# A change to a kernel

A Trainium2 kernel in Tile. Each change is traced through the code before it is run; then its result is given, and at the end why.

## The inputs

From the reference program:

~~~python
kernel_name = 'mk_adj_preln_d2_adj_128_8f1b4a'
~~~

The reference program's inputs, by name, type and shape:

~~~text
x: float32 [16, 1024, 128]
adj: float32 [1024, 1024]
L0_gnn_weight: float32 [128, 128]
L0_gnn_bias: float32 [128]
L1_gnn_w3_w: float32 [128, 256]
L1_gnn_w3_b: float32 [128]
L1_gnn_u3_w: float32 [128, 128]
L1_gnn_u3_b: float32 [128]
L1_gnn_w4_w: float32 [128, 256]
L1_gnn_w4_b: float32 [128]
L1_gnn_w5_w: float32 [128, 256]
L1_gnn_w5_b: float32 [128]
L1_gnn_u5_w: float32 [128, 128]
L1_gnn_u5_b: float32 [128]
~~~

## The kernel

This version passes the check below.

~~~python
from contextlib import ExitStack
import concourse.bass as bass
import concourse.tile as tile
from concourse import mybir
from concourse._compat import with_exitstack
from concourse.masks import make_identity
F32 = mybir.dt.float32
AF = mybir.ActivationFunctionType
ALU = mybir.AluOpType
PSUM = bass.MemoryType.PSUM
P = 128
HALF = 512
BLK = 256
STEPS = 5
EPS = 1e-5
SQ = 32
NSQ = P // SQ
W3A, W3B, W4A, W4B, W5A, W5B, U3, U5, WG = range(9)
B3, B4, B5, BU3, BU5 = range(5)
EARLY = (
    ("=p3", "p3"),
    ("=p2", "p2"),
    ("a3", "q3", "+", "q4"),
    ("a9", "p3", "+", "a3"),
    ("a10", "p2", "-", "a3"),
    ("a1", "q1", "-", "q3"),
    ("a7", "p3", "-", "a1"),
    ("a2", "q1", "+", "q2"),
    ("a8", "p2", "+", "a2"),
    ("a4", "q1", "+", "q4"),
    ("=q4", "q4"),
    ("a13", "p4", "+", "a9"),
)
LATE = (
    ("a6 a5", "p23", "+", "q23"),
    ("a15", "p1", "+", "a8"),
    ("a18", "p4", "+", "a15"),
    ("a16", "a18", "-", "a2"),
    ("a17", "a16", "+", "a1"),
    ("=p1", "p1"),
    ("=p4", "p4"),
    ("a19", "q4", "+", "a18"),
    ("a14", "p1", "-", "a7"),
    ("a11", "q2", "+", "a3"),
    ("a12", "a13", "+", "a10"),
)
FORM = {a: i for i, a in enumerate(" ".join(f[0] for f in EARLY + LATE).split())}
PRODUCTS = (
    ("T", "=p3", 1, 0),
    ("U", "=p2", 1, 1),
    ("V", "a9", 2, 0),
    ("W", "a10", 2, 1),
    ("X", "a3", 3, 0),
    ("R", "a7", 1, 0),
    ("S", "a8", 1, 1),
    ("D1", "a4", 4, 0),
    ("D2", "=q4", 4, 0),
    ("O", "a13", 3, 0),
    ("Y", "a1", 1, 0),
    ("Z", "a2", 1, 1),
    ("M", "a5", 2, 0),
    ("N", "a6", 2, 1),
    ("J", "a16", 4, 0),
    ("K", "a17", 1, 0),
    ("L", "a18", 1, 1),
    ("A1", "=p1", 3, 0),
    ("A2", "=p4", 3, 0),
    ("F", "a19", 4, 0),
    ("H", "a14", 1, 0),
    ("I", "a15", 1, 1),
    ("E", "a11", 2, 0),
    ("G", "=q4", 2, 1),
    ("B", "a12", 1, 0),
    ("C", "=p4", 1, 1),
)
RIGHT = {p[0]: i for i, p in enumerate(PRODUCTS)}
OPENS = {"T": 1, "V": 2, "X": 3, "D1": 4, "J": 4, "F": 4}
RIGHT_SUMS = (
    ("N", "R24", "-", "R14"),
    ("Z", "R21", "-", "R24"),
    ("T", "R31", "-", "R34"),
    ("B", "R32", "+", "R33"),
    ("G", "R44", "-", "R34"),
    ("S", "N", "-", "R21"),
    ("t0", "R13", "+", "R14"),
    ("J", "R12", "+", "t0"),
    ("t1", "R23", "+", "R24"),
    ("K", "J", "-", "t1"),
    ("H", "t1", "-", "t0"),
    ("t2", "R31", "+", "R33"),
    ("R", "H", "-", "t2"),
    ("Y", "R", "-", "R12"),
    ("t3", "R12", "+", "R32"),
    ("M", "t3", "-", "R42"),
    ("t4", "K", "+", "B"),
    ("W", "t4", "-", "R22"),
    ("O", "R42", "-", "t4"),
    ("U", "W", "+", "R21"),
    ("X", "W", "m", "R34"),
    ("V", "O", "-", "R34"),
    ("A2", "R41", "-", "O"),
    ("F", "O", "+", "R43"),
    ("L", "t1", "-", "F"),
    ("I", "R14", "-", "L"),
    ("t5", "t1", "-", "R44"),
    ("C", "R43", "-", "t5"),
    ("t6", "R11", "+", "S"),
    ("D1", "t6", "-", "R"),
    ("D2", "A2", "-", "D1"),
)
SINGLES = (("A1", 0, 0), ("E", 1, 1))
ANY, BLOCK, HOLD = range(3)
FREE = (7, 10, 17, 24)
PLAIN = ((0, 0), (1, 1), (0, 1), (1, 0))
UNITS = ((1, 0), (1, 1), (0, 0), (0, 1))
@with_exitstack
def tile_two_gnn_layers(
    ctx: ExitStack,
    tc: tile.TileContext,
    x: bass.AP,
    adjT: bass.AP,
    weights: bass.AP,
    biases: bass.AP,
    gbias: bass.AP,
    out: bass.AP,
):
    nc = tc.nc
    pin = tc.keep_in_program_order
    B, N, D = x.shape
    NC = N // P
    NH = N // HALF
    CH = HALF // P
    NB = N // BLK
    SB = BLK // P
    pairs = B // 2
    const = ctx.enter_context(tc.tile_pool(name="const", bufs=1))
    pre = ctx.enter_context(tc.tile_pool(name="pre", bufs=4))
    nat = ctx.enter_context(tc.tile_pool(name="nat", bufs=4))
    flip = ctx.enter_context(tc.tile_pool(name="flip", bufs=2))
    tr = ctx.enter_context(tc.tile_pool(name="tr", bufs=6))
    agg = ctx.enter_context(tc.tile_pool(name="agg", bufs=1))
    work = ctx.enter_context(tc.tile_pool(name="work", bufs=4))
    small = ctx.enter_context(tc.tile_pool(name="small", bufs=2))
    dram = ctx.enter_context(tc.tile_pool(name="dram", bufs=1, space=bass.MemoryType.DRAM))
    ps_m = ctx.enter_context(tc.tile_pool(name="ps_m", bufs=1, space=PSUM))
    ps_g = ctx.enter_context(tc.tile_pool(name="ps_g", bufs=4, space=PSUM))
    def dma(out, in_):
        pin(nc.sync.dma_start(out=out, in_=in_))
    def by_slots(ap):
        return ap.rearrange("(p c) d -> p c d", c=NC)
    def load_x(b, parts=1):
        xt = pre.tile([P, NC, D], F32, tag="xt", name=f"xt_{b}")
        for k in range(parts):
            cs = bass.ts(k, NC // parts)
            dma(xt[:, cs], by_slots(x[b])[:, cs])
        return xt
    right_op = const.tile([P, len(PRODUCTS), SB, BLK], F32, tag="right", name="right_op")
    forms = const.tile([P, len(FORM), SB, D], F32, tag="forms", name="forms")
    raw = [[None] * NH for _ in range(NB)]
    def load_adj(i, g):
        if g == 0:
            t = nat.tile([P, N], F32, tag="hN", name=f"raw_{i}")
        else:
            first = len(FORM) - (NB - i) * 2 * SB
            t = forms[:, first : first + 2 * SB].rearrange("p s j d -> p (s j d)")
        raw[i][g] = t.rearrange("p (c n) -> p c n", c=SB)
        parts = SB if (i, g) == (0, 0) else 1
        for k in range(parts):
            cs = bass.ts(k, SB // parts)
            dma(raw[i][g][:, cs], adjT[:, bass.ts(i, SB), bass.ts(g, HALF)][:, cs])
    xts = {0: load_x(0, 2)}
    load_adj(0, 0)
    xts[1] = load_x(1)
    for g in range(NH):
        for i in range(NB):
            if (i, g) != (0, 0):
                load_adj(i, g)
    for b in range(2, 4):
        xts[b] = load_x(b)
    for name, i, j in SINGLES:
        dma(right_op[:, RIGHT[name]], adjT[:, bass.ts(i, SB), bass.ts(j, BLK)])
    gb = const.tile([P, D], F32, tag="gb", name="gb")
    dma(gb, gbias.to_broadcast([P, D]))
    w_sb = const.tile([P, 9, D], F32, tag="w", name="w_sb")
    dma(w_sb, weights)
    b_sb = const.tile([P, 5], F32, tag="b", name="b_sb")
    dma(b_sb, biases)
    mhalf = const.tile([P, NC], F32, tag="mhalf", name="mhalf")
    pin(nc.gpsimd.memset(mhalf, -0.5))
    ident = const.tile([P, P], F32, tag="ident", name="ident")
    make_identity(nc, ident)
    between = {}
    def adj_sums(first, last):
        def operand(name):
            if name in RIGHT:
                return right_op[:, RIGHT[name]]
            if name in between:
                return between[name]
            i, j = int(name[1]) - 1, int(name[2]) - 1
            return raw[i][j // 2][:, :, bass.ts(j % 2, BLK)]
        for dst, a, op, b in RIGHT_SUMS[first:last]:
            if dst not in RIGHT:
                tag = "rz"[len(between) % 2]
                t = work.tile([P, HALF], F32, tag=tag, name=f"between_{dst}")
                between[dst] = t.rearrange("p (c n) -> p c n", c=SB)
            o = operand(dst)
            if op == "+":
                pin(nc.vector.tensor_add(o, operand(a), operand(b)))
            elif op == "-":
                pin(nc.vector.tensor_sub(o, operand(a), operand(b)))
            else:
                pin(
                    nc.vector.scalar_tensor_tensor(
                        o, operand(a), -1.0, operand(b), ALU.mult, ALU.subtract
                    )
                )
    bsum = const.tile([P, 3], F32, tag="bsum", name="bsum")
    def weight_sums():
        for wa, wb in ((W3A, W3B), (W4A, W4B), (W5A, W5B)):
            pin(nc.vector.tensor_add(w_sb[:, wa, :], w_sb[:, wa, :], w_sb[:, wb, :]))
        pin(nc.vector.tensor_sub(w_sb[:, W3A, :], w_sb[:, W3A, :], w_sb[:, W4A, :]))
        for i, (ba, bb) in enumerate(((B3, BU3), (B4, BU3), (B5, BU5))):
            pin(nc.vector.tensor_add(bsum[:, i : i + 1], b_sb[:, ba : ba + 1], b_sb[:, bb : bb + 1]))
    def normalize(dst, src, nm, then, in_halves=False):
        stats, mv, ve, rstd, nmr = {}, {}, {}, {}, {}
        every, first, second = range(NC), range(CH), range(CH, NC)
        def statistics(i, cs):
            if i not in stats:
                stats[i] = small.tile([P, NC, 6], F32, tag="stats", name=f"stats_{nm}{i}")
            for c in cs:
                pin(nc.vector.bn_stats(stats[i][:, c, :], src[i][:, c, :]))
        def scales(i, cs=every):
            if i not in mv:
                mv[i] = small.tile([P, NC, 2], F32, tag="mv", name=f"mv_{nm}{i}")
                ve[i] = small.tile([P, NC], F32, tag="ve", name=f"ve_{nm}{i}")
                rstd[i] = small.tile([P, NC], F32, tag="rstd", name=f"rstd_{nm}{i}")
                nmr[i] = small.tile([P, NC], F32, tag="nmr", name=f"nmr_{nm}{i}")
            for c in cs:
                pin(nc.vector.bn_aggr(mv[i][:, c, :], stats[i][:, c, :]))
            part = slice(cs[0], cs[-1] + 1)
            pin(nc.vector.tensor_scalar_add(ve[i][:, part], mv[i][:, part, 1], EPS))
            pin(nc.gpsimd.tensor_tensor(rstd[i][:, part], ve[i][:, part], mhalf[:, part], ALU.pow))
        def shift(i, cs=every):
            part = slice(cs[0], cs[-1] + 1)
            pin(
                nc.vector.scalar_tensor_tensor(
                    nmr[i][:, part], mv[i][:, part, 0], -1.0, rstd[i][:, part], ALU.mult, ALU.mult
                )
            )
        def relu(i, cs=every):
            for c in cs:
                pin(
                    nc.scalar.activation(
                        dst[i][:, :, c, :],
                        src[i][:, c, :].rearrange("p (a e) -> p a e", e=SQ),
                        AF.Relu,
                        bias=nmr[i][:, c : c + 1],
                        scale=rstd[i][:, c : c + 1],
                    )
                )
        yield ANY
        if in_halves:
            for cs in (first, second):
                statistics(0, cs)
                scales(0, cs)
            shift(0, first)
            relu(0, first)
            statistics(1, first)
            shift(0, second)
            relu(0, second)
            statistics(1, second)
            scales(1)
            shift(1)
            relu(1)
            return
        statistics(0, first)
        yield ANY
        statistics(0, second)
        yield ANY
        scales(0)
        yield ANY
        statistics(1, first)
        yield ANY
        shift(0)
        relu(0, first)
        statistics(1, second)
        yield ANY
        relu(0, second)
        scales(1)
        then(0)
        yield ANY
        shift(1)
        relu(1, first)
        yield ANY
        relu(1, second)
        then(1)
    def make_forms(hN, which):
        def operand(name):
            names = name.split()
            if names[0] in FORM:
                f = forms[:, FORM[names[0]] : FORM[names[0]] + len(names)]
                return f.rearrange("p i s (a e) -> p a (i s) e", e=SQ)
            h, first, last = hN["pq".index(name[0])], int(name[1]), int(name[-1])
            return h[:, :, (first - 1) * SB : last * SB, :]
        def piece(form):
            def run():
                o = operand(form[0])
                if len(form) == 2:
                    pin(nc.scalar.copy(o, operand(form[1])))
                elif form[2] == "+":
                    pin(nc.vector.tensor_add(o, operand(form[1]), operand(form[3])))
                else:
                    pin(nc.vector.tensor_sub(o, operand(form[1]), operand(form[3])))
            return run
        return [piece(f) for f in which]
    def aggregate(hN, nm, place, spare=False):
        banks = {}
        late = make_forms(hN, LATE)
        def halves(bank):
            return banks[bank].rearrange("p (h n) -> p h n", h=2)
        def multiply(k):
            name, form, bank, half = PRODUCTS[k]
            opens = OPENS.get(name)
            if opens:
                if spare and opens < 3:
                    banks[bank] = ps_g.tile([P, HALF], F32, tag="pg", name=f"b{name}_{nm}")
                else:
                    banks[bank] = ps_m.tile([P, HALF], F32, tag=f"b{bank}", name=f"b{name}_{nm}")
            for c in range(SB):
                pin(
                    nc.tensor.matmul(
                        halves(bank)[:, half],
                        forms[:, FORM[form], c, :],
                        right_op[:, RIGHT[name], c, :],
                        start=bool(opens) and c == 0,
                        stop=c == SB - 1,
                        skip_group_check=True,
                    )
                )
        def pair_of(bank, name):
            t = agg.tile([P, 2, BLK], F32, tag="tap", name=f"{name}_{nm}", bufs=4)
            pin(nc.scalar.copy(t, halves(bank)))
            return t
        def one_of(bank, name, tag=None):
            t = agg.tile([P, BLK], F32, tag=tag or name, name=f"{name}_{nm}")
            pin(nc.scalar.copy(t, halves(bank)[:, 0]))
            return t
        def scratch(name):
            return agg.tile([P, BLK], F32, tag=name, name=f"{name}_{nm}")
        def add(o, a, b):
            pin(nc.vector.tensor_add(o, a, b))
        def sub(o, a, b):
            pin(nc.vector.tensor_sub(o, a, b))
        def both(t):
            return t.unsqueeze(1).to_broadcast([P, 2, BLK])
        mT, m, v = [], {}, {}
        def blocks(i):
            return mT[i].rearrange("p (j n) -> p j n", j=NB)
        def outputs():
            for i in range(2):
                mT.append(agg.tile([P, N], F32, tag="mT", name=f"mT_{nm}_{i}", bufs=2))
                for j in range(NB):
                    m["PQ"[i] + str(j + 1)] = blocks(i)[:, j]
                m["PQ"[i]] = mT[i].rearrange("p (g h n) -> p g h n", g=2, h=2)[:, :, 1, :]
        def follow(n):
            if n == 2:
                v["tu"] = pair_of(1, "tu")
            elif n == 4:
                v["vw"] = pair_of(2, "vw")
            elif n == 5:
                v["x"] = one_of(3, "x")
            elif n == 6:
                outputs()
                v["c"] = scratch("c")
                add(v["c"], v["vw"][:, 0], v["vw"][:, 1])
            elif n == 7:
                v["rs"] = pair_of(1, "rs")
                add(m["P1"], v["tu"][:, 0], v["tu"][:, 1])
                sub(m["P1"], m["P1"], v["c"])
            elif n == 10:
                v["g"] = one_of(3, "g")
            elif n == 9:
                v["d"] = one_of(4, "d", "j")
            elif n == 11:
                sub(m["Q1"], v["d"], v["rs"][:, 0])
                sub(m["Q1"], m["Q1"], v["rs"][:, 1])
            elif n == 12:
                v["yz"] = pair_of(1, "yz")
                v["o"] = scratch("o")
                sub(v["o"], v["g"], v["c"])
            elif n == 14:
                v["mn"] = pair_of(2, "mn")
                add(m["Q"], v["yz"], both(v["x"]))
            elif n == 15:
                v["j"] = one_of(4, "j")
            elif n == 16:
                v["f"] = scratch("f")
                add(v["f"], v["mn"][:, 0], v["mn"][:, 1])
                sub(v["f"], v["f"], v["x"])
            elif n == 17:
                v["kl"] = pair_of(1, "kl")
                add(m["Q1"], m["Q1"], v["f"])
                sub(m["P3"], v["j"], v["o"])
            elif n == 19:
                add(m["Q3"], v["kl"][:, 0], v["kl"][:, 1])
                sub(m["Q3"], m["Q3"], v["j"])
            elif n == 20:
                sub(m["Q3"], m["Q3"], v["f"])
                add(m["P1"], halves(3)[:, 0], m["P1"])
            elif n == 22:
                v["hi"] = pair_of(1, "hi")
                add(m["Q3"], halves(4)[:, 0], m["Q3"])
            elif n == 24:
                sub(m["P3"], m["P3"], v["hi"][:, 0])
                sub(m["P3"], m["P3"], v["hi"][:, 1])
            elif n == 25:
                sub(m["Q"], halves(2), m["Q"])
            elif n == 26:
                add(m["P"], halves(1), both(v["o"]))
        for k in range(len(PRODUCTS)):
            multiply(k)
            follow(k + 1)
            if k < len(late):
                late[k]()
            place(k + 1)
        return mT
    def aggregate_plainly(hN, nm, place):
        mT = [agg.tile([P, N], F32, tag="mT", name=f"mT_{nm}_{i}", bufs=2) for i in range(2)]
        k = 0
        for g in range(NH):
            for i in range(2):
                bank = ps_g.tile([P, HALF], F32, tag="pg", name=f"pq_{nm}_{i}_{g}")
                for c in range(NC):
                    pin(
                        nc.tensor.matmul(
                            bank,
                            hN[i][:, c, :],
                            raw[c // SB][g][:, c % SB],
                            start=c == 0,
                            stop=c == NC - 1,
                        )
                    )
                    if c == CH - 1:
                        k += 1
                        place(k)
                pin(nc.scalar.copy(mT[i][:, bass.ts(g, HALF)], bank))
                k += 1
                place(k)
        return mT
    def scratch_for(kind, nm):
        scratch = dram.tile([P, N], F32, tag=f"{kind}_{nm}", name=f"{kind}_{nm}")
        return scratch, scratch.rearrange("(a y) (k f) -> k y a f", a=NSQ, k=NSQ)
    def by_blocks(hN, k):
        return hN[bass.ts(k, SQ)].rearrange("y a j e -> y a (j e)")
    def natural_tile(nm, tag="hN"):
        return nat.tile([P, NSQ, NC, SQ], F32, tag=tag, name=f"{tag}_{nm}")
    def squares_of_half(sq, g):
        return sq[:, :, bass.ts(g, CH), :].rearrange("p k j e -> p j k e")
    def transposed_half(hT, g):
        return hT[:, bass.ts(g, HALF)].rearrange("p (j k e) -> p j k e", j=CH, k=NSQ)
    def natural_from(hT, nm):
        stored = {}
        for i in (1, 0):
            sq = flip.tile([P, NSQ, NC, SQ], F32, tag="sq", name=f"sq_{nm}_{i}")
            for g in range(NH):
                pin(nc.vector.transpose(squares_of_half(sq, g), transposed_half(hT[i], g)))
            scratch, stored[i] = scratch_for("fn", f"{nm}_{i}")
            dma(scratch, sq.rearrange("p k j e -> p (k j e)"))
        hN = {}
        for i in (1, 0):
            hN[i] = natural_tile(f"{nm}_{i}")
            for k in range(NSQ):
                dma(by_blocks(hN[i], k), stored[i][k])
        return [hN[0], hN[1]]
    def transposed_from(scratch, nm):
        sq = flip.tile([P, NSQ, NC, SQ], F32, tag="sq", name=f"sqt_{nm}")
        dma(sq.rearrange("p k j e -> p (k j e)"), scratch)
        hT = tr.tile([P, N], F32, tag="hT", name=f"hT_{nm}")
        def squares(g):
            return lambda: pin(nc.vector.transpose(transposed_half(hT, g), squares_of_half(sq, g)))
        return hT, [squares(g) for g in range(NH)]
    parked = {}
    bias_of = {}
    x1s = {}
    begun = set()
    fixed = {}
    todo = []
    background = {"gen": None, "kind": None}
    def proceed():
        background["kind"] = next(background["gen"], None)
    def put(k, *pieces):
        fixed.setdefault(k, []).extend(pieces)
    def place(k):
        for piece in fixed.pop(k, ()):
            piece()
        if k in FREE or k in ("r1", "r3", "z2"):
            if todo and k in (10, 17, 24, "z2"):
                todo.pop(0)()
            elif background["kind"] == ANY:
                proceed()
    def prelude(pair, kept=None):
        both = (2 * pair, 2 * pair + 1)
        for b in both:
            if b not in xts:
                xts[b] = load_x(b)
        xt = [xts.pop(b) for b in both]
        yield ANY
        yield ANY
        while pair % 2 == 0 and pair > 2 and pair - 2 not in begun:
            yield HOLD
        h0 = [natural_tile(f"a{b}", "hP") for b in both]
        if kept is not None:
            slots = [h.rearrange("p a j e -> p (a j e)").rearrange("p (j d) -> p j d", d=D) for h in h0]
            h0 = [s.rearrange("p j (a e) -> p a j e", e=SQ) for s in slots]
        def add_bias(i):
            for c in range(NC):
                pin(nc.gpsimd.tensor_add(xt[i][:, c, :], xt[i][:, c, :], gb))
        if kept is not None:
            bias_of[pair] = lambda: [add_bias(i) for i in range(2)]
        then = add_bias if kept is None else lambda i: None
        yield from normalize(h0, xt, f"a{pair}", then, in_halves=pair == 0)
        background["h"] = h0
        yield BLOCK
        if kept is not None:
            aT = aggregate_plainly(slots, f"a{pair}", place)
        else:
            aT = aggregate(h0, f"a{pair}", background["place"], spare=True)
        for i, g in PLAIN:
            yield ANY
            pt = ps_g.tile([P, CH, D], F32, tag="pg", name=f"po_{both[i]}_{g}")
            for j in range(CH):
                pin(
                    nc.tensor.matmul(
                        pt[:, j, :],
                        aT[i][:, bass.ts(g * CH + j, P)],
                        w_sb[:, WG, :],
                        start=True,
                        stop=True,
                    )
                )
            half = xt[i][:, bass.ts(g, CH), :]
            pin(nc.vector.tensor_add(half, pt, half))
        for i, b in enumerate(both):
            x1s[b] = dram.tile([P, NC, D], F32, tag=f"x1d_{b}", name=f"x1d_{b}")
        hN = [natural_tile(f"b{b}", "hP") for b in both]
        parked[pair] = []
        def park(i):
            scratch, blocks = scratch_for("ft", f"{both[i]}")
            for k in range(NSQ):
                dma(blocks[k], by_blocks(hN[i], k))
            dma(x1s[both[i]], xt[i])
            parked[pair].append((scratch, blocks))
        yield from normalize(hN, xt, f"b{pair}", park)
        if kept is not None:
            kept[pair] = hN
    def preludes(first):
        for pair in range(first, pairs):
            yield from prelude(pair)
    def gates(mT, hT, nm):
        def view(t, u):
            return t[u[0]][:, bass.ts(u[1], HALF)]
        def add(bank, w, moving, start, stop):
            pin(
                nc.tensor.matmul(
                    bank, w_sb[:, w, :], moving, start=start, stop=stop, skip_group_check=True
                )
            )
        banks, rh, z = {}, {}, {}
        for k, u in enumerate(UNITS):
            tag = f"{nm}_{u[0]}{u[1]}"
            pg = ps_g.tile([P, HALF], F32, tag="pg", name=f"pr_{tag}")
            add(pg, W4A, view(mT, u), True, False)
            add(pg, U3, view(hT, u), False, True)
            r = work.tile([P, HALF], F32, tag="r", name=f"r_{tag}")
            pin(nc.scalar.activation(r, pg, AF.Sigmoid, bias=bsum[:, 1:2]))
            pin(nc.vector.tensor_mul(r, r, view(hT, u)))
            banks[u], rh[u] = pg, r
            place(f"r{k}")
        for k, u in enumerate(UNITS):
            add(banks[u], W3A, view(mT, u), False, True)
            t = work.tile([P, HALF], F32, tag="z", name=f"z_{nm}_{u[0]}{u[1]}")
            pin(nc.scalar.activation(t, banks[u], AF.Sigmoid, bias=bsum[:, 0:1]))
            z[u] = t
            place(f"z{k}")
        for u in UNITS:
            tag = f"{nm}_{u[0]}{u[1]}"
            pg = ps_g.tile([P, HALF], F32, tag="pg", name=f"pv_{tag}")
            add(pg, W5A, view(mT, u), True, False)
            add(pg, U5, rh[u], False, True)
            hv = work.tile([P, HALF], F32, tag="hv", name=f"hv_{tag}", bufs=3)
            pin(nc.scalar.activation(hv, pg, AF.Tanh, bias=bsum[:, 2:3]))
            h = view(hT, u)
            pin(nc.vector.tensor_sub(hv, hv, h))
            pin(nc.vector.tensor_mul(hv, hv, z[u]))
            pin(nc.vector.tensor_add(h, h, hv))
    state = {}
    def begin(i, pair, hN):
        state[i] = {"pair": pair, "step": 0, "hN": hN}
    def transposes(i, pair):
        both = {k: transposed_from(parked[pair][k][0], f"{2 * pair + k}") for k in (1, 0)}
        state[i]["next hT"] = [both[k][0] for k in range(2)]
        return both[1][1] + both[0][1]
    GATE_PLACES = ("r0", "r0", "r0", "r1", "r2", "r3", "z0", "z0", "z1", "z2", "z2", "z3")
    def step(i):
        st = state[i]
        pair, n = st["pair"], st["step"]
        nm = f"{pair}_{n}"
        if n == 0:
            st["hT"] = st.pop("next hT")
        hT = st["hT"]
        last = n == STEPS - 1
        final = last and pair == pairs - 1
        follower = pair + 2
        new = None
        if last and follower < pairs:
            for k, piece in zip(("r0", "r1", "r2", "r3"), transposes(i, follower)):
                put(k, piece)
            new = [natural_tile(f"{follower}_{k}", "hP") for k in range(2)]
            for k in (1, 0):
                for q in range(NSQ):
                    dma(by_blocks(new[k], q), parked[follower][k][1][q])
        if final:
            st["x1"] = [load_x1(2 * pair + k) for k in range(2)]
        mT = aggregate(st["hN"], nm, place)
        begun.add(pair)
        if background["kind"] == HOLD:
            proceed()
        other = state[1 - i]
        block = background["kind"] == BLOCK
        following = background["h"] if block else other["hN"] if other["pair"] is not None else None
        if following is not None:
            for k, piece in zip(GATE_PLACES, make_forms(following, EARLY)):
                put(k, piece)
        gates(mT, hT, nm)
        if final:
            finish(pair, hT)
            st["pair"] = None
            return
        if last and not final:
            st["x1"] = [load_x1(2 * pair + k) for k in range(2)]
        for piece in fixed.pop("layout", ()):
            piece()
        hN = natural_from(hT, nm)
        st["step"] += 1
        st["hN"] = hN
        if last:
            for k in range(2):
                todo.extend(output(2 * pair + k, st["x1"][k], hN[k]))
            if new is not None:
                nxt = st["next hT"]
                begin(i, follower, new)
                state[i]["next hT"] = nxt
            else:
                st["pair"] = None
        if block:
            ops = dict(zip(range(14, 26), make_forms(other["hN"], EARLY)))
            background["place"] = lambda k: ops[k]() if k in ops else None
            proceed()
            for k in range(1, 5):
                put(k, proceed)
    def load_x1(b):
        x1 = pre.tile([P, NC, D], F32, tag="xt", name=f"x1_{b}")
        dma(x1, x1s[b])
        return x1
    def finish(pair, hT):
        x1 = state[pair % 2]["x1"]
        banks = {}
        for k, (i, g) in enumerate(UNITS):
            banks[i, g] = ps_m.tile([P, CH, D], F32, tag=f"b{k + 1}", name=f"pf_{i}_{g}")
            half = x1[i][:, bass.ts(g, CH), :]
            pin(
                nc.tensor.matmul(
                    banks[i, g], ident, half, start=True, stop=False, skip_group_check=True
                )
            )
        for i, g in UNITS:
            for j in range(CH):
                pin(
                    nc.tensor.matmul(
                        banks[i, g][:, j, :],
                        hT[i][:, bass.ts(g * CH + j, P)],
                        ident,
                        start=False,
                        stop=True,
                        skip_group_check=True,
                    )
                )
            half = x1[i][:, bass.ts(g, CH), :]
            pin(nc.scalar.copy(half, banks[i, g]))
            dma(by_slots(out[2 * pair + i])[:, bass.ts(g, CH)], half)
    def output(b, x1, h):
        def piece(g):
            def run():
                js = bass.ts(g, CH)
                part = x1[:, js, :].rearrange("p j (a e) -> p a j e", e=SQ)
                pin(nc.vector.tensor_add(part, part, h[:, :, js, :]))
                if g == NH - 1:
                    dma(by_slots(out[b]), x1)
            return run
        return [piece(g) for g in range(NH)]
    kept = {}
    one, two = prelude(0, kept), prelude(1, kept)
    def run(gen, n=1):
        for _ in range(n):
            next(gen, None)
    def later(gen, n=1):
        return lambda: run(gen, n)
    run(one, 4)
    put(1, lambda: adj_sums(0, 5))
    put(2, lambda: adj_sums(5, 10))
    put(3, lambda: adj_sums(10, 15))
    put(4, later(two, 5))
    put(5, later(two, 2))
    put(6, later(two, 2), lambda: bias_of[0]())
    put(7, later(two, 2), lambda: adj_sums(15, 19))
    put(8, lambda: adj_sums(19, 23), lambda: bias_of[1]())
    run(one)
    def begin_first():
        begin(0, 0, kept[0])
        early = make_forms(kept[0], EARLY)
        for piece in early[:4]:
            piece()
        put(7, *early[4:8])
        put(8, *early[8:])
        squares = transposes(0, 0)
        put(4, squares[0], squares[1])
        put(5, squares[2], squares[3])
    put(1, later(one, 4))
    put(2, later(one, 2))
    put(3, later(one, 2))
    put(4, later(one, 2), lambda: adj_sums(23, 27))
    put(5, later(one, 2), lambda: adj_sums(27, len(RIGHT_SUMS)))
    put(6, begin_first)
    run(two)
    weight_sums()
    def begin_second():
        begin(1, 1, kept[1])
        put("layout", *transposes(1, 1))
        background["gen"] = preludes(2)
        proceed()
    for k in range(1, 5):
        put(k, later(two))
    for k in range(6, 22, 2):
        put(k, later(two))
    put(22, begin_second)
    state[1] = {"pair": None}
    step(0)
    step(1)
    while any(st["pair"] is not None for st in state.values()):
        for i in range(2):
            if state[i]["pair"] is not None:
                step(i)
    for piece in todo:
        piece()
def kernel(**inputs):
    import numpy as np
    import concourse.bacc as bacc
    from concourse.bass_utils import run_bass_kernel_spmd
    def at(name):
        return np.asarray(inputs[name])
    B, N, D = at("x").shape
    nch = N // P
    adj = at("adj").reshape(P, nch, P, nch)
    mats = []
    for name in ("L1_gnn_w3_w", "L1_gnn_w4_w", "L1_gnn_w5_w"):
        w = at(name)
        mats += [w[:, :D].T, w[:, D:].T]
    mats += [at("L1_gnn_u3_w").T, at("L1_gnn_u5_w").T, at("L0_gnn_weight")]
    cols = [at(f"L1_gnn_{n}_b") for n in ("w3", "w4", "w5", "u3", "u5")]
    laid = {
        "x": at("x"),
        "adjT": adj.transpose(2, 3, 1, 0).reshape(P, nch, N),
        "weights": np.stack(mats, axis=1),
        "biases": np.stack(cols, axis=1),
        "gbias": at("L0_gnn_bias").reshape(1, D),
    }
    nc = bacc.Bacc("TRN2", target_bir_lowering=False, num_devices=1)
    arrays, args = {}, []
    for name, a in laid.items():
        a = np.ascontiguousarray(a)
        arrays[f"in_{name}_dram"] = a
        args.append(nc.dram_tensor(f"in_{name}_dram", a.shape, mybir.dt.from_np(a.dtype), kind="ExternalInput").ap())
    args.append(nc.dram_tensor("out_0_dram", (B, N, D), F32, kind="ExternalOutput").ap())
    with tile.TileContext(nc) as tc:
        tile_two_gnn_layers(tc, *args)
    r = run_bass_kernel_spmd(nc, [arrays], core_ids=[0])
    return r.results[0]["out_0_dram"]
~~~

## The check

Each version is built for the chip and then run in the instruction-level simulator with its race detector on. The run must end, and the outputs must be finite and agree with the reference within bounds. A version can fail by a data race, a semaphore race, a deadlock, NaN or inf, wrong values, a read of memory that it has not written, or a refusal by the build. The simulator fills memory that was never written with NaN and refuses most reads of bytes that still belong to an earlier tile. Tile gives a tile its slot at its first write; tiles of one tag take their slots in the order in which the code first writes them, while other ready work may be reordered; a deadlock over slots is found when the kernel is built.

## Change 1, to the kernel above

~~~diff
--- before.py
+++ after.py
@@ -458,20 +458,18 @@
         return sq[:, :, bass.ts(g, CH), :].rearrange("p k j e -> p j k e")
     def transposed_half(hT, g):
         return hT[:, bass.ts(g, HALF)].rearrange("p (j k e) -> p j k e", j=CH, k=NSQ)
-    def natural_from(hT, nm):
-        stored = {}
-        for i in (1, 0):
-            sq = flip.tile([P, NSQ, NC, SQ], F32, tag="sq", name=f"sq_{nm}_{i}")
-            for g in range(NH):
-                pin(nc.vector.transpose(squares_of_half(sq, g), transposed_half(hT[i], g)))
-            scratch, stored[i] = scratch_for("fn", f"{nm}_{i}")
-            dma(scratch, sq.rearrange("p k j e -> p (k j e)"))
-        hN = {}
-        for i in (1, 0):
-            hN[i] = natural_tile(f"{nm}_{i}")
-            for k in range(NSQ):
-                dma(by_blocks(hN[i], k), stored[i][k])
-        return [hN[0], hN[1]]
+    def squares_to_dram(hT, nm):
+        sq = flip.tile([P, NSQ, NC, SQ], F32, tag="sq", name=f"sq_{nm}")
+        for g in range(NH):
+            pin(nc.vector.transpose(squares_of_half(sq, g), transposed_half(hT, g)))
+        scratch, blocks = scratch_for("fn", nm)
+        dma(scratch, sq.rearrange("p k j e -> p (k j e)"))
+        return blocks
+    def natural_from(blocks, nm):
+        hN = natural_tile(nm)
+        for k in range(NSQ):
+            dma(by_blocks(hN, k), blocks[k])
+        return hN
     def transposed_from(scratch, nm):
         sq = flip.tile([P, NSQ, NC, SQ], F32, tag="sq", name=f"sqt_{nm}")
         dma(sq.rearrange("p k j e -> p (k j e)"), scratch)
@@ -494,7 +492,7 @@
         for piece in fixed.pop(k, ()):
             piece()
         if k in FREE or k in ("r1", "r3", "z2"):
-            if todo and k in (10, 17, 24, "z2"):
+            if todo and k in (17, 24, "r3", "z2"):
                 todo.pop(0)()
             elif background["kind"] == ANY:
                 proceed()
@@ -556,7 +554,7 @@
     def preludes(first):
         for pair in range(first, pairs):
             yield from prelude(pair)
-    def gates(mT, hT, nm):
+    def gates(mT, hT, nm, then):
         def view(t, u):
             return t[u[0]][:, bass.ts(u[1], HALF)]
         def add(bank, w, moving, start, stop):
@@ -582,7 +580,7 @@
             pin(nc.scalar.activation(t, banks[u], AF.Sigmoid, bias=bsum[:, 0:1]))
             z[u] = t
             place(f"z{k}")
-        for u in UNITS:
+        for k, u in enumerate(UNITS):
             tag = f"{nm}_{u[0]}{u[1]}"
             pg = ps_g.tile([P, HALF], F32, tag="pg", name=f"pv_{tag}")
             add(pg, W5A, view(mT, u), True, False)
@@ -593,6 +591,8 @@
             pin(nc.vector.tensor_sub(hv, hv, h))
             pin(nc.vector.tensor_mul(hv, hv, z[u]))
             pin(nc.vector.tensor_add(h, h, hv))
+            if k % NH == NH - 1:
+                then(u[0])
     state = {}
     def begin(i, pair, hN):
         state[i] = {"pair": pair, "step": 0, "hN": hN}
@@ -631,18 +631,23 @@
         if following is not None:
             for k, piece in zip(GATE_PLACES, make_forms(following, EARLY)):
                 put(k, piece)
-        gates(mT, hT, nm)
+        stored = {}
+        def turn(k):
+            if final:
+                return
+            if last and k == 1:
+                st["x1"] = [load_x1(2 * pair + k) for k in range(2)]
+            stored[k] = squares_to_dram(hT[k], f"{nm}_{k}")
+        gates(mT, hT, nm, turn)
         if final:
             finish(pair, hT)
             st["pair"] = None
             return
-        if last and not final:
-            st["x1"] = [load_x1(2 * pair + k) for k in range(2)]
         for piece in fixed.pop("layout", ()):
             piece()
-        hN = natural_from(hT, nm)
+        hN = {k: natural_from(stored[k], f"{nm}_{k}") for k in (1, 0)}
         st["step"] += 1
-        st["hN"] = hN
+        st["hN"] = [hN[k] for k in range(2)]
         if last:
             for k in range(2):
                 todo.extend(output(2 * pair + k, st["x1"][k], hN[k]))
~~~

### Trace

1. The diff, in order.
 - `natural_from(hT, nm)` is split. `squares_to_dram` takes a `flip` tile of tag "sq" (2 slots), writes it with two VectorE transposes and stores it to a DRAM tile "fn_…". `natural_from(blocks, nm)` takes an "hN" tile and loads four blocks.
 - `place`: the `todo` places become (17, 24, "r3", "z2") instead of (10, 17, 24, "z2").
 - `gates` gains `then`, called in the third loop when `k % NH == NH - 1`.
 - `step`: `turn(k)` issues the x1 loads (tag "xt") when `last`, then `squares_to_dram`. The `"layout"` pop stays after `gates`, and the loads into hN come after that pop.

2. Geometry of the split. `aggregate` and `RIGHT_SUMS` use a 4 by 4 block scheme, so N = 4·256 = 1024, NH = 2, NC = 8. One sq tile is [128, 4, 8, 32] F32, 4096 bytes per partition, as before. Tags and `bufs` are unchanged, so space does not grow. The transpose operands are the same SBUF views on VectorE, so legality is unaltered.

3. Is hT complete when `then` reads it? `UNITS = ((1, 0), (1, 1), (0, 0), (0, 1))`.
 - k = 0 updates hT[1] columns 0:512; 0 % 2 ≠ 1, so there is no call.
 - k = 1 updates hT[1] columns 512:1024, then `then(1)`.
 - k = 2 updates hT[0] columns 0:512.
 - k = 3 finishes hT[0], then `then(0)`.
 
 The updates `pin(nc.vector.tensor_add(h, h, hv))` are written before the transposes, so Tile records the read after the write. hT[1] is not read by units of row 0: `view(t, u)` selects `t[u[0]]`. The values are the intended ones.

4. Names and indices. `turn(1)` fills `stored[1]` and `turn(0)` fills `stored[0]`; `{k: natural_from(stored[k], …) for k in (1, 0)}` finds both. The comprehension `for k in range(2)` in `turn` has its own scope, so the argument k survives. DRAM tags "fn_{nm}_{i}" stay unique per step. `output(..., hN[k])` indexes a dict with 0 and 1. Nothing is unwritten here.

5. The `todo` places. `output` gives two pieces per tile and two tiles, so four pieces. The next step pops them at 17, 24, "r3", "z2": four pops. "r3" and "z2" pass the outer test `k in ("r1", "r3", "z2")`. The last pop is still at "z2", before that step's hN or x1 tiles are first written. Place 10 now falls to `proceed()` while "r3" goes to `todo`; the number of background advances is equal. It closes.

6. The x1 loads in `turn(1)`. They now precede the sq store on the sync queue, in place of following the third loop. No `place` call sits in the third loop, so no background piece lies between the old and new points. The earlier holders of "xt" have their last accesses written by "z2" either way. It closes.

7. Slots of tag "sq". Who else takes them? `transposed_from` does: `sq = flip.tile([P, NSQ, NC, SQ], F32, tag="sq", name=f"sqt_{nm}")` with `dma(sq…, scratch)` written at once, while the reading transposes are returned as pieces to be run later. `flip` has `bufs=2`. The callers are taken in turn.
 - Pair 0: `begin_first` runs at place 6 of the second prelude's `aggregate_plainly`. It calls `transposes(0, 0)`, taking both slots, and puts the four squares at places 4 and 5. That aggregation has gone past 4 and 5, so they run at places 4 and 5 of `step(0)`'s `aggregate`. Both slots are then releasable.
 - Pair 1: `put(22, begin_second)` is registered after `run(two)`, so it fires at place 22 of `step(0)`'s `aggregate`, which has 26 products. `put("layout", *transposes(1, 1))` evaluates `transposes` there: sqt_3 and sqt_2 are written by DMA, taking both slots. Their four reading transposes are stored under "layout".
 - Followers: `transposes(i, follower)` goes to "r0" to "r3", all in the first loop of `gates`, before any `turn`.

8. When is "layout" consumed? `place` is called with integers and with "r…" and "z…" keys, never "layout". The only pop is `for piece in fixed.pop("layout", ()):`, which follows `gates(mT, hT, nm, turn)`.

9. `step(0)` by hand, pair 0, n = 0, `last` false, `final` false.
 - Place 22: sqt_3 in one slot, sqt_2 in the other.
 - `gates`, third loop, k = 1: `then(1)`, so `turn(1)`, so `squares_to_dram(hT[1], "0_0_1")`. A third tile of tag "sq" is created, and its first write is `pin(nc.vector.transpose(squares_of_half(sq, 0), …))`.
 - That write needs a slot. The older tile sqt_3 is released only after its accessors, which include the two "layout" transposes into hT_3.
 - Those transposes are written later, after `gates`, on the same VectorE, and are pinned by `tc.keep_in_program_order`.

10. Can anything break that? Question: may the scheduler lift the layout transposes above the sq_0_0_1 transpose? Both are wrapped in `pin` on VectorE, so program order holds them. Question: could sq_0_0_1 get its slot ahead of the sqt tiles? Tiles of one tag are first written in code order, and the sqt DMAs at place 22 come first. Question: is there a third slot? `bufs=2` says no. The Trainium skill's DVE scalar-operands page calls the VectorE queue one in-order queue, so the hardware would not pass the stalled write either.

11. In the earlier order the pop came before `natural_from`, so the layout transposes freed both slots ahead of the new sq writes. The diff moves the writes across that line and leaves the pop behind. The cycle is: sq_0_0_1's write waits for sqt_3's slot; the slot waits for the layout transposes; they wait in pinned order behind that write.

12. Forecast: steps 3 to 6 close. Step 9 is a slot cycle met in the very first `step(0)`, on every schedule, before any value can be compared. The build should find the deadlock.

Verdict before the run: it deadlocks (chance of passing: 3 in 100).

### Result

The version deadlocked.

~~~text
DeadlockException: Deadlock detected!
Tile sq_0_0_1_854 (needed by I-855, InstStreamTranspose from kernel.py::464) is waiting for a slot of tag 'sq' of pool 'flip' (bufs=2); all of that tag's slots are held by sqt_2_760, sqt_3_757.
If the tiles on a line above must be live at the same time, raise bufs= for their tag or give some of them another tag.
  line 789, in kernel: with tile.TileContext(nc) as tc:
~~~

## Trying a fix

Steps 9 to 11 found this fault: I-855 is the first write of sq_0_0_1_854, and sqt_2_760 with sqt_3_757 fill both slots of 'sq'. The "layout" pop must precede the first `squares_to_dram`; the start of `turn` is the latest such place.

~~~diff
--- before.py
+++ after.py
@@ -636,4 +636,6 @@
             if final:
                 return
+            for piece in fixed.pop("layout", ()):
+                piece()
             if last and k == 1:
                 st["x1"] = [load_x1(2 * pair + k) for k in range(2)]
@@ -644,6 +646,4 @@
             st["pair"] = None
             return
-        for piece in fixed.pop("layout", ()):
-            piece()
         hN = {k: natural_from(stored[k], f"{nm}_{k}") for k in (1, 0)}
         st["step"] += 1
~~~

In `step(0)` the four layout transposes now come before sq_0_0_1 in VectorE order. They wait only for DMAs written by place 22, so both slots come free, and `turn(0)` finds the key already popped. The hT tiles fit in six slots. The remaining risk is a second fault hidden behind the first: place 10 now advances the background earlier while `todo` is filled, which can bring a BLOCK one step forward. That seems sound. Chance of passing: 86 in 100.

The patched version passed the check.

The pass confirms that running the stored readers inside `turn` cures the fault; it was not run on a chip. The moved `squares_to_dram` calls, the moved x1 loads and the new `todo` places all stay, but all four layout transposes now precede hT[0]'s third-loop updates on VectorE. "must precede" and "latest such place" overstate: the first two pieces suffice before `turn(1)`'s write, and the other two could follow it, before `turn(0)`'s. By the same rule "r0" to "r3" of that step should serve too. The stated risk at place 10 does not arise: wherever `todo` is filled at place 10, the kind is HOLD, or None once the preludes have ended, so nothing advances there and no BLOCK comes a step forward.

## Why change 1 failed

The deciding rule is that a tile's slot frees only after all of its accessors, while `pin` holds the VectorE instructions in the order written; a reader written behind the write that needs its slot can therefore never free it. The rule comes from the code and the check's slot rules.

On a chip. The build stops while the instructions are being ordered, so no program exists and nothing reaches a chip.

The trace in hindsight. The forecast was right, and for the right cause: steps 7 to 11 reach it, and step 9 finds the very tile.

Step 5 is false where it says "before that step's hN or x1 tiles are first written". In a final step, `if final:` loads x1 before `aggregate`, so ahead of the pop at "z2". Tag "xt" has `bufs=4`, for two old and two new tiles. Its claim that "the number of background advances is equal" also fails if B is at least 10: in pair 2's step with n = 0 the kind is HOLD until after `aggregate`, so the old places advance at "r1" and "r3" and the new ones at "r1" alone. For the same reason "Place 10 now falls to `proceed()`" is false in the steps with `todo` filled: the kind there is HOLD or None.

Step 6 rested on an assertion about the earlier holders of "xt". For such a B it is false as written: pair 4's `xt` tiles, loaded in the step before, still wait unread at HOLD when pair 0's last step issues its x1 loads. The patched version keeps both the moved x1 loads and the changed `todo` places, so its pass settles those doubts for the check.

To carry over. When a change moves the first write of a pool tile earlier, or the last accesses of older tiles of its tag later, list the older tiles of that tag with accesses still to be written, and check that the accesses that must free the slot are not held behind the new write, by pinned order on one engine or by a dependence on it.
